# A change to a kernel

A Trainium2 kernel in Tile. Each change is traced through the code before it is run; then its result is given, and at the end why.

## The inputs

From the reference program:

~~~python
kernel_name = 'mk_gnn_preln_d1_gnn_r8_851e41'
_drawn_inputs = setup_inputs
def setup_inputs(seed: int=0):
    np.random.seed(seed)
    _w = jnp.asarray
    def _rec_inputs():
        import jax
        import jax.numpy as jnp
        _gk = jax.random.key(seed)
        x = -0.000202 + 1 * jax.random.normal(jax.random.fold_in(_gk, 1), (12500, 128), jnp.float32)
        src = jax.random.randint(jax.random.fold_in(_gk, 2), (200000,), 0, 12500, jnp.int32)
        dst = jnp.minimum((12500 * jax.random.uniform(jax.random.fold_in(_gk, 3), (200000,)) ** 2.0).astype(jnp.int32), 99999)
        _o = jnp.argsort(dst, stable=True)
        src = src[_o]
        dst = dst[_o]
        edge_attr_64 = 0.000155561 + 1.00019 * jax.random.normal(jax.random.fold_in(_gk, 11), (200000, 64), jnp.float32)
        return (x, src, dst, edge_attr_64)
    x, src, dst, edge_attr_64 = _rec_inputs()
    def _L0_gnn_setup():
        import jax, jax.numpy as jnp
        import numpy as np
        N_NODES, N_EDGES = (6250, 75000)
        NODE_DIM, EDGE_DIM = (128, 64)
        H, HD = (4, 32)
        key = jax.random.key(seed)
        k = jax.random.split(key, 6)
        node_features = jax.random.normal(k[0], (N_NODES, NODE_DIM), jnp.float32)
        edge_indices = jax.random.randint(k[1], (2, N_EDGES), 0, N_NODES, jnp.int32)
        edge_features = jax.random.normal(k[2], (N_EDGES, EDGE_DIM), jnp.float32)
        W_node = jax.random.normal(k[3], (H * HD, NODE_DIM), jnp.float32) / np.sqrt(NODE_DIM).astype(np.float32)
        W_edge = jax.random.normal(k[4], (H * HD, EDGE_DIM), jnp.float32) / np.sqrt(EDGE_DIM).astype(np.float32)
        a = jax.random.normal(k[5], (H, 3 * HD), jnp.float32)
        return {'node_features': node_features, 'edge_indices': edge_indices, 'edge_features': edge_features, 'W_node': W_node, 'W_edge': W_edge, 'a': a}
    _L0_gnn_all = _L0_gnn_setup()
    _L0_gnn_in = {k: v for k, v in _L0_gnn_all.items() if k in ('W_node', 'W_edge', 'a')}
    del _L0_gnn_all
    return {'x': x, 'src': src, 'dst': dst, 'edge_attr_64': edge_attr_64, 'L0_gnn_W_node': _L0_gnn_in['W_node'], 'L0_gnn_W_edge': _L0_gnn_in['W_edge'], 'L0_gnn_a': _L0_gnn_in['a']}
def setup_inputs(seed=0):
    import zlib
    import numpy as np
    out = dict(_drawn_inputs(seed))
    spreads = {}
    factors = {}
    for name, (base, spread) in spreads.items():
        noise = np.random.default_rng([zlib.crc32(name.encode()), seed]).standard_normal(out[name].shape)
        drawn = base * np.exp(spread * noise) if base else spread * noise
        out[name] = jnp.asarray(drawn.astype(out[name].dtype))
    for name, factor in factors.items():
        out[name] = (out[name] * factor).astype(out[name].dtype)
    return out
~~~

## The kernel

This version passes the check below. Parts that the changes do not touch are left out, as marked.

~~~python
# ... lines 1 to 4 stand in the diff
from concourse.masks import make_identity
from concourse._compat import with_exitstack
F32 = mybir.dt.float32
BF16 = mybir.dt.bfloat16
I32 = mybir.dt.int32
AF = mybir.ActivationFunctionType
OP = mybir.AluOpType
AX = mybir.AxisListType
P = 128
H, HD = 4, 32
HW = HD + 1
D = H * HD
# ... lines 17 to 19 left out
R_CNT, R_SRC, ROW = H * HW, H * HW + 1, H * HW + 5
J = 4
GE = J * P
NE = GE - 1
WIDE, NARROW = 112, 80
QG = 4
SBG = 16
PIECES = 3
SIDE = PIECES * H
NODE_T = 9
AT_ONCE = 4
RAW, MORE = 4, 2
QUADS = 8
ROWS_FROM, ROWS_AHEAD, ROW_BUFS = 6, 7, 3
# ... lines 34 to 40 stand in the diff
    return [(i, min(step, total - i)) for i in range(0, total, step)]
def class_of(q):
    return next(c[1:] for c in CLASSES if c[0] is None or q < c[0])
def node_windows(G):
    return [(q, g0 + i, k) for q, (g0, m) in enumerate(blocks(G, QG))
            for i, k in blocks(m, class_of(q)[0])]
@with_exitstack
def kernel_body(
    ctx: ExitStack,
    tc: tile.TileContext,
# ... lines 51 to 65 left out
):
# ... lines 67 to 69 left out
    G = dst_rows.shape[0]
    assert x.shape[0] >= max(NP, N + PARTS * WIDE) and x.shape[1] == D == P
    assert PARTS * WIDE >= QG * NARROW
    consts = ctx.enter_context(tc.tile_pool(name="consts", bufs=1))
    dram = ctx.enter_context(tc.tile_pool(name="dram", bufs=1, space=bass.MemoryType.DRAM))
    table = dram.tile([NP, ROW], F32, name="table")
    side = dram.tile([NP, SIDE], BF16, name="side")
    ident = consts.tile([P, P], F32, name="ident")
    make_identity(nc, ident)
# ... lines 79 to 83 left out
    lane = consts.tile([P, WIDE], F32, name="lane")
    nc.gpsimd.iota(lane, pattern=[[1, WIDE]], base=0, channel_multiplier=0,
                   allow_small_or_imprecise_dtypes=True)
    ones = consts.tile([P, P], F32, name="ones")
    nc.vector.memset(ones, 1.0)
    srci = consts.tile([P, G, J], I32, name="srci")
    slot = consts.tile([P, G, J], F32, name="slot")
    all_windows = node_windows(G)
    W = len(all_windows)
    windows_in = {}
    for w, (q, _, _) in enumerate(all_windows):
# ... lines 95 to 102 left out
    quads = blocks(G, QG)
    nq = len(quads)
    first_fold = nq - FOLDS
    g_fold = quads[first_fold][0]
    assert class_of(first_fold) == (1, NARROW)
    raw = RAW
# ... lines 109 to 111 left out
    ga_all = consts.tile([P, QUADS, QG, J, ROW], F32, name="ga")
    GA, GATHERED = {}, set()
# ... lines 114 to 124 left out
    def gather(q, rows, width, lo, hi):
        g0, m = quads[q]
        ga = GA[q] = ga_all[:, q % QUADS]
# ... lines 128 to 140 left out
    def together(*steps):
        steps = list(steps)
        while steps:
            steps = [st for st in steps if next(st, steps) is not steps]
    by_tile = lambda d, t0, T: d.rearrange("(p t) c -> p t c", p=P)[:, t0:t0 + T, :]
    with tc.manual_schedule():
        nc.sync.dma_start(srci[:, :g_raw], src_by_edge[:, :g_raw])
        GATHERED.update(range(raw))
        early = [(q, i) for q in range(raw + 1) for i in range(raws(q))]
        for _ in range(AT_ONCE):
# ... lines 151 to 224 left out
        def converted(q, psum, turn_pool, copy):
            ga = GA[q]
# ... lines 227 to 255 left out
        raw_pool = ctx.enter_context(tc.tile_pool(name="raw", bufs=2))
        load = ctx.enter_context(tc.tile_pool(name="load", bufs=3))
        EA, DB, PW = {}, {}, {}
# ... lines 259 to 261 left out
        def fetch_features(q):
            g0, m = quads[q]
            ea = EA[q] = load.tile([P, QG, 2, P], F32, name="ea")
            nc.sync.dma_start(ea[:, :m], edge_t[:, g0:g0 + m])
        def fetch_targets(q):
            g0, m = quads[q]
# ... lines 268 to 273 left out
        ) as node_ps, tc.tile_pool(name="index", bufs=1) as index, tc.tile_pool(
            name="index_ps", bufs=1, space=bass.MemoryType.PSUM
        ) as index_ps:
# ... lines 277 to 318 left out
            ends = [3, 6]
# ... lines 320 to 332 left out
            def node_scaled(b):
                if b < len(sets):
                    HN[b] = node.tile([P, NODE_T, D], F32, name="hn", bufs=2)
                    yield from scaled(HN[b], XT.pop(b), sets[b][1], *MV.pop(b))
            waiting = []
            def turn_nodes(b, t1, m, row):
                hT_ps = node_ps.tile([P, 512], F32, name="hT_ps")
                hT_ps = hT_ps[:, 0:3 * P].rearrange("p (t e) -> p t e", e=P)
                for t in range(m):
                    nc.tensor.transpose(hT_ps[:, t, :], HN[b][:, t1 + t, :], ident)
                hT = node.tile([P, 3, P], F32, name="hT")
                nc.vector.tensor_copy(hT[:, :m, :], hT_ps[:, :m, :])
                waiting.append((b, t1, m, hT, row))
            def node_values():
                b, t1, m, hT, row = waiting.pop(0)
# ... lines 348 to 360 left out
            def pieces():
                tp = node.tile([P, NT, PIECES, H], BF16, name="tp", bufs=1)
                for k in range(PIECES):
                    nc.vector.tensor_copy(tp[:, :, k, :], tgt)
                    if k < PIECES - 1:
# ... lines 366 to 370 left out
            together(node_statistics(0))
            together(node_statistics(1), node_scaled(0))
            index_steps = indexed()
            norm_raw = several(1, raw_statistics(raw_pool, 0), raw_scaled(0))
            step, steps = 0, sum(-(-T // 3) for T in sizes) - 9
            for b, (t0, T) in enumerate(sets):
                load_nodes(b + 4)
                if b >= len(sets) - 3 and b - len(sets) + 3 < min(2, nq):
# ... lines 379 to 383 left out
                for t1, m in blocks(T, 3):
# ... lines 385 to 387 left out
                    next(later, None)
                    next(soon, None)
                    while n_early - len(early) < min(step * n_early // steps + 1, n_early):
                        gather_early()
                    step += 1
                    if 4 <= b < 8:
                        next(index_steps, None)
                    if b >= len(sets) - 5:
                        next(norm_raw, None)
                together(later, soon)
            assert not early
            node_values()
            pieces()
# ... lines 401 to 407 stand in the diff
        q0 = sum(supers[-1]) if supers else 0
# ... lines 409 to 414 stand in the diff
        XW, LG, AT, U, DR = {}, {}, {}, {}, {}
        const_ps = ps.tile([P, 512], F32, name="const_ps")
        lane_ps, node_ps = const_ps[:, 0:WIDE], const_ps[:, WIDE:WIDE + W]
        share_ps, *sums_ps = [
            const_ps[:, at:at + n * QG * H].rearrange("p (g j h) -> p g j h", g=QG, h=H)
            for at, n in ((WIDE + W, 1), (512 - 2 * QG * J * H, J), (512 - QG * J * H, J))]
        share_ps = share_ps[:, :, 0, :]
        assert WIDE + W + QG * H + 2 * QG * J * H <= 512
        nc.vector.tensor_copy(lane_ps, lane)
        nc.vector.tensor_copy(node_ps, node_at)
        tops = consts.tile([1, H, len(supers) + 1], F32, name="tops")
        nc.vector.memset(tops, 0.0)
        def groups(s):
            q0, m = supers[s]
            g0 = quads[q0][0]
            return g0, quads[q0 + m - 1][0] + quads[q0 + m - 1][1] - g0
        U8 = mybir.dt.uint8
        def windows(of, size, w, n, engine=mybir.EngineType.SP):
# ... lines 433 to 438 left out
        due = {"weights": [], "inputs": [], "results": []}
        def issue(*kinds, all_of=False):
            for kind in kinds:
                for _ in range(len(due[kind]) if all_of else min(1, len(due[kind]))):
                    nc.sync.dma_start(*due[kind].pop(0))
        def fetch_windows(q):
            w, n = windows_in[q]
            span = class_of(q)[1]
            pw = PW[q] = load.tile([P, QG, SIDE], BF16, name="pw")
            at = windows(base_side, 2 * SIDE, w, n)
            due["weights"] += [(as_bytes(pw[:span, i, :]), rows_at(side, at[i], 2 * SIDE, span))
                               for i in range(n)]
        ROWS = {}
        inputs = work.tile([P, 4, QG, D], F32, name="inputs", bufs=1)
        nc.vector.memset(inputs[0:1], 0.0)
        nodes_at = lambda d, at: rows_at(d, at, 4 * D, PARTS * WIDE).rearrange(
            "(b p) c -> p b c", p=WIDE)
        def fetch_inputs(q):
            w, n = windows_in[q]
            span = class_of(q)[1]
            xw = XW[q] = inputs[:, q % 4]
            if q >= first_fold:
                at = ROWS[q] = windows(base_row, 4 * D, w, 1)
                due["inputs"].append((as_bytes(xw[1:1 + WIDE, 0:PARTS, :]), nodes_at(x, at[0])))
                return
            at = ROWS[q] = windows(base_row, 4 * D, w, n)
            due["inputs"] += [(as_bytes(xw[1:1 + span, i, :]), rows_at(x, at[i], 4 * D, span))
                              for i in range(n)]
        def fetch(q):
# ... lines 468 to 470 left out
            if q not in GATHERED:
                GATHERED.add(q)
                gather(q, table, ROW, raws(q), quads[q][1])
        def fetch_rows(s):
            g0, m = groups(s)
            dr = DR[s] = turned.tile([SBG * H, NE + 2], I32, name="dr", bufs=2)
            nc.sync.dma_start(dr[0:H * m, :],
                              dst_rows[g0:g0 + m, :].unsqueeze(0).to_broadcast([H, m, NE + 2]))
        def open_logits(q):
            if q == supers[of_quad[q]][0]:
                fetch_rows(of_quad[q])
            if q + 2 < nq:
                fetch(q + 2)
            AT[q] = work.tile([P, QG, GE], BF16, name="at")
            LG[q] = ps.tile([P, QG, J, PIECES, H], F32, name="lg")
        def logits(q, i):
            g0, m = quads[q]
            if i >= m:
                return
            ea, db, at, lg = EA[q], DB[q], AT[q], LG[q]
            k, span = class_of(q)
            w0 = windows_in[q][0]
            sw = PW[q][:span, i // k, :]
            nc.vector.tensor_tensor(
                at[:span, i, :],
                node_ps[:span, w0 + i // k:w0 + i // k + 1].to_broadcast([span, GE]),
                db[:span, i, :], op=OP.is_equal)
            for w in range(2):
                for j in (2 * w, 2 * w + 1):
                    nc.tensor.matmul(lg[:, i, j].rearrange("p k h -> p (k h)"),
                                     at[:span, i, j * P:(j + 1) * P], sw,
                                     start=i + j == 0, stop=False, skip_group_check=True)
                nc.tensor.matmul(lg[:, i, 2 * w:2 * w + 2, 0, :], ea[:, i, w, :], wblk,
                                 start=False, stop=True, skip_group_check=True)
        ST = {}
        def add_pieces(q):
            if q not in ST:
                m = quads[q][1]
# ... lines 509 to 511 left out
        def add_sources(q):
            s = of_quad[q]
            g0, m = quads[q]
            s0, sm = groups(s)
            if s not in U:
                U[s] = turned.tile([P, J, SBG * H], F32, name="U", bufs=2)
            u = U[s][:, :, 0:sm * H].rearrange("p j (h g) -> p g j h", h=H)[:, g0 - s0:g0 - s0 + m]
            add_pieces(q)
            nc.vector.tensor_tensor(u, ST.pop(q)[:, :m], GA[q][:, :m, :, R_SRC:R_SRC + H], op=OP.add)
            for kept in (EA, DB, PW, AT, LG):
                del kept[q]
        class acc_pool:
            @staticmethod
# ... lines 525 to 535 stand in the diff
            dr = DR.pop(s)
            earlier = dr[:R, 0:NE + 1]
            if 0 < s < len(supers) - 1:
                before_ps = ps.tile([P, GE], F32, name="t_ps")
                nc.scalar.copy(before_ps[:R], earlier)
                earlier = before_ps[:R]
            kp = KP[s] = turned.tile([SBG * H, GE + 1], F32, name="kp")
            nc.vector.tensor_tensor(kp[:R, 1:GE + 1], dr[:R, 1:NE + 2], earlier,
                                    op=OP.is_equal)
        def softmax(s):
            g0, m = groups(s)
            R = m * H
            kp = KP.pop(s)
            same, same_next = kp[:R, 1:GE], kp[:R, 2:GE + 1]
            if s == len(supers) - 1:
                add_pieces(state["logits"])
                yield
            flush()
            u = U.pop(s)
            t_ps = ps.tile([P, GE], F32, name="t_ps")
            for j in range(J):
                nc.tensor.transpose(t_ps[:R, j * P:(j + 1) * P], u[:, j, :R], ident)
            low = turned.tile([P, NE], F32, name="low")
# ... lines 559 to 562 left out
            run = turned.tile([SBG * H, GE], F32, name="run")
            nc.vector.memset(run[:R, 0:1], 0.0)
            run_e = run[:R, 1:GE]
            final = s == len(supers) - 1
            if not final:
                nc.scalar.copy(low[:R], att)
            yield
            raw = run_e if final else att
            nc.vector.tensor_tensor_scan(raw, same, att, initial=0.0, op0=OP.mult, op1=OP.max)
            nc.vector.tensor_tensor_scan(raw[:, ::-1], same_next[:, ::-1], raw[:, ::-1],
                                         initial=0.0, op0=OP.mult, op1=OP.max)
            if final:
                nc.scalar.copy(low[:R], att)
            two = turned.tile([SBG * H, 2], F32, name="two")
            for k, at in enumerate((GE - 1, 1)):
                nc.vector.tensor_copy(two[:R, k:k + 1], raw[:, at - 1:at])
            ex_ps = ps.tile([P, 2 * J * SBG * H], F32, name="ex_ps", bufs=2)
            other = ex_ps[:, J * SBG * H:]
            row_ps = other[0:1, 0:2 * R].rearrange("o (k h g) -> o k h g", k=2, h=H)
            for k in range(2):
                nc.tensor.matmul(other[0:1, k * R:(k + 1) * R], two[:R, k:k + 1], ident[:R, :R],
                                 start=True, stop=True)
            yield
            ends = turned.tile([1, 2, H, SBG + 1], F32, name="ends")
            nc.vector.tensor_copy(ends[:, 0, :, 0], tops[:, :, s])
            nc.vector.memset(ends[:, 1, :, m], 0.0)
            for h in range(H):
                nc.vector.tensor_tensor_scan(ends[:, 0, h, 1:m + 1], thru[:, g0:g0 + m],
                                             row_ps[:, 0, h, :], initial=tops[:, h, s:s + 1],
                                             op0=OP.mult, op1=OP.max)
                nc.vector.tensor_tensor_scan(
                    ends[:, 1, h, 0:m][:, ::-1], thru_back[:, g0:g0 + m][:, ::-1],
                    row_ps[:, 1, h, :][:, ::-1], initial=0.0, op0=OP.mult, op1=OP.max)
            nc.vector.tensor_copy(tops[:, :, s + 1], ends[:, 0, :, m])
            into = turned.tile([1, 2, SBG * H], F32, name="into")
            for k in range(2):
                nc.vector.tensor_copy(into[:, k, :R].rearrange("o (h g) -> o h g", h=H),
                                      ends[:, k, :, k:k + m])
            fac = turned.tile([1, H], F32, name="fac", bufs=2)
            nc.vector.tensor_tensor(fac, ends[:, 0, :, 0], ends[:, 1, :, 0], op=OP.max)
            nc.vector.tensor_tensor(fac, ends[:, 0, :, 0], fac, op=OP.subtract)
            nc.scalar.activation(fac, fac, AF.Exp)
            col_ps = other[0:R, 2 * R:2 * R + 2]
# ... lines 606 to 613 stand in the diff
            nc.vector.tensor_tensor_scan(att, same, raw, initial=col[:R, 0:1], op0=OP.mult,
                                         op1=OP.max)
            top = att
            nc.vector.tensor_tensor_scan(top[:, ::-1], same_next[:, ::-1], att[:, ::-1],
                                         initial=col[:R, 1:2], op0=OP.mult, op1=OP.max)
            ex = turned.tile([SBG * H, GE], F32, name="ex")
            nc.vector.memset(ex[:R, 0:1], 0.0)
            nc.vector.tensor_tensor(ex[:R, 1:GE], low[:R], top, op=OP.subtract)
            nc.scalar.activation(ex[:R, 1:GE], ex[:R, 1:GE], AF.Exp)
            nc.vector.scalar_tensor_tensor(run_e, same_next, 0.0, top,
                                           op0=OP.is_equal, op1=OP.mult)
            yield
            for j in range(J):
                nc.tensor.transpose(ex_ps[:, j * SBG * H:j * SBG * H + R], ex[:R, j * P:(j + 1) * P],
                                    ident[:R, :R])
            other = acc_pool.tile([P, 512], F32, name="acc")
# ... lines 630 to 638 stand in the diff
            nc.vector.memset(xs[:, :, 0:m], 1.0)
            nc.scalar.copy(xs[:, :, m:m + R], top_ps)
            XS[s] = ex_ps[:, 0:J * SBG * H].rearrange("p (j r) -> p j r", j=J), xs, fac
            yield
        ROW_TILES = {}
        def loaded_by_row(engine, kind, a_quad, j):
            chunks = [(q, i) for q, i, c in by_row if c == j]
            arrived = [tc.alloc_semaphore(f"rows_{j}_{b}") for b in range(ROW_BUFS)]
            def sources_of(q, i):
                e = (quads[q][0] + i) * GE + j * P
# ... lines 649 to 653 left out
            for k, (q, i) in enumerate(chunks):
                at_row = work.tile([1, P], I32, name=f"at_row{j}")
                nc.vector.tensor_scalar(at_row, of, float(4 * ROW), None, op0=OP.mult)
                to = work.tile([P, ROW], F32, name=f"by_row{j}", bufs=ROW_BUFS)
                for p in range(P):
# ... lines 659 to 666 left out
                    tc.add_to_no_dep_group(f"rows{q}_{i}_{j}", row.ins)
# ... lines 668 to 670 left out
        def load_rows(steps, q, n):
            for _ in range(n if q >= (ROWS_FROM if steps is by_scalar else SYNC_FROM) else 0):
                next(steps, None)
        def take_rows(q):
            for i, j in [at[1:] for at in by_row if at[0] == q]:
                to, arrived, count = ROW_TILES.pop((q, i, j))
                nc.scalar.wait_ge(arrived, count)
                taken = nc.scalar.copy(GA[q][:, i, j, :], to)
                tc.declare_no_dep(taken.ins, group=f"rows{q}_{i}_{j}",
                                  reason="a semaphore counts the rows of this chunk")
                tc.declare_fence(taken.ins, group=f"rows{q}_{i}_{j}")
        by_scalar = loaded_by_row(nc.scalar, mybir.EngineType.Activation, *scalar_rows)
        next(by_scalar)
        by_sync = loaded_by_row(nc.sync, mybir.EngineType.SP, *sync_rows)
        next(by_sync)
# ... lines 686 to 697 stand in the diff
        def carried_in(q, i, ga, fc):
            if not quads[q][0] + i:
                return
            before = state["before"]
            into = ga[0:1, i, 0, 0:R_CNT + 1]
            if fc is None:
                nc.scalar.copy(into, before[0:1, 0:R_CNT + 1])
            else:
                nc.vector.tensor_tensor(
                    into[:, 0:H * HW].rearrange("p (h w) -> p h w", w=HW),
                    before[0:1, 0:H * HW].rearrange("p (h w) -> p h w", w=HW),
                    fc.unsqueeze(2).to_broadcast([1, H, HW]), op=OP.mult)
                nc.scalar.copy(into[:, R_CNT:], before[0:1, R_CNT:R_CNT + 1])
        def complete_window(q, i, ga, hot, pt, acc, fc):
            carry(q, i, ga, hot, acc, fc, True)
            load_rows(by_scalar, q, BEHIND_COUNT + BEHIND_SUMS)
            summed(q, i, pt, acc, None)
        def summed(q, i, pt, acc, bank):
            k, span = class_of(q)
            state["before"] = acc
            if k > 1:
                den = work.tile([P, H], F32, name="den_of")
                nc.scalar.activation(den[:1 + span], acc[:, R_SRC:R_SRC + H], AF.Exp, scale=-1.0)
                divisions.append((q, None, den, i // k, bank))
                return
            nc.scalar.copy(pt[:1 + span, i, :], acc)
            parts = (2,) if first_fold - 2 <= q < first_fold else ()
            if i + 1 in parts or i == windows_in[q][1] - 1:
                lo = max([at for at in parts if at <= i], default=0)
                den = work.tile([P, QG, H], F32, name="den")
                nc.scalar.activation(den[:1 + span, lo:i + 1, :],
                                     pt[:1 + span, lo:i + 1, R_SRC:R_SRC + H], AF.Exp, scale=-1.0)
                divisions.append((q, pt, den, lo, i + 1))
        HOT, RES = {}, {}
        hot_all = work.tile([P, 3, QG, J, 1 + WIDE], F32, name="hot", bufs=1)
        def marks(q):
# ... lines 734 to 745 stand in the diff
                val, val, weight.unsqueeze(3).to_broadcast([P, J, H, HW]), op=OP.mult)
# ... lines 747 to 756 stand in the diff
            s0, sm = groups(s)
            ga = GA.pop(q)
            heads = lambda t: t[:, :, 0:sm * H].rearrange("p j (h g) -> p j h g", h=H)
# ... lines 760 to 781 stand in the diff
                    acc = bank[0:1 + span, 0:ROW]
                    fc = fac if g == s0 else None
                carried = new and g > 0
                for j in range(1 if carried else 0, J):
                    nc.tensor.matmul(acc, hot[:, i, j, 0:1 + span], ga[:, i, j, :],
                                     start=new and j == (1 if carried else 0), stop=i % k > 1 and i % k == k - 1 and j == J - 1)
                complete(new)
                if k == 1:
                    begun.append((q, i, ga, hot, pt, acc, fc))
                if i % k == 1:
                    carry(q, i - 1, ga, hot, acc, fc, k == 2)
                if i == m - 1:
# ... lines 794 to 800 stand in the diff
                yield
        SHIFT = {}
        for a in range(first_fold, nq):
            SHIFT[a] = ga_all[:, (a + 2) % QUADS].rearrange("p g j r -> p (g j r)")[
                :, 0:QG * PARTS * (1 + WIDE)].rearrange("p (g b c) -> p g b c", b=PARTS, c=1 + WIDE)
        rel = consts.tile([P, FOLDS, QG, PARTS], F32, name="rel")
        least = consts.tile([P, 1], F32, name="least")
        def relative():
            nc.vector.scalar_tensor_tensor(least, ident[:, 0:1], -float(PAD), part,
                                           op0=OP.mult, op1=OP.add)
            for q in range(first_fold, nq):
                w, n = windows_in[q]
                to = rel[:, q - first_fold, :n]
                nc.vector.tensor_tensor(to[:, :, 0], node_at[:, w:w + n],
                                        node_at[:, w:w + 1].to_broadcast([P, n]), op=OP.subtract)
                for b in range(PARTS)[::-1]:
                    nc.vector.tensor_scalar(to[:, :, b], to[:, :, 0], least, -1.0 - b * WIDE,
                                            op0=OP.add, op1=OP.add)
                yield
        def shifts(q, i):
            to = SHIFT[q][:1 + NARROW, i]
            R = 1 + NARROW
            nc.vector.memset(to[:, :, 0:1], 0.0)
            nc.vector.tensor_copy(to[:, 0, 0:1], ident[:R, 0:1])
            nc.vector.tensor_tensor(
                to[:, :, 1:1 + WIDE], lane_ps[:R].unsqueeze(1).to_broadcast([R, PARTS, WIDE]),
                rel[:R, q - first_fold, i].unsqueeze(2).to_broadcast([R, PARTS, WIDE]),
                op=OP.is_equal)
        def folded():
            s = len(supers) - 1
            s0, sm = groups(s)
            ex, xs, fac = XS[s]
            heads = lambda t: t[:, :, 0:sm * H].rearrange("p j (h g) -> p j h g", h=H)
            beside = xs[:, :, 0:sm * (H + 1)].rearrange("p j (h g) -> p g j h", g=sm)
            order = [(q, i) for q in range(first_fold, nq) for i in range(quads[q][1])]
            rows = {q: GA.pop(q) for q in range(first_fold, nq)}
# ... lines 837 to 844 stand in the diff
                    carried_in(first_fold, 0, rows[first_fold], fac if g_fold == s0 else None)
            while divisions:
                divide(*divisions.pop(0))
            banks, accs, pts = {}, {}, {}
            def chunks(q, i):
                bank = ps.tile([P, 512], F32, name="acc", bufs=3)
                accs[q, i] = bank[0:1 + NARROW, 0:ROW]
                for j in range(0 if i else 1, J):
                    nc.tensor.matmul(accs[q, i], HOT[q][:, i, j, 0:1 + NARROW], rows[q][:, i, j, :],
                                     start=j == (0 if i else 1), stop=i > 0 and j == J - 1)
            def copied(q, i):
                if q not in pts:
                    pts[q] = work.tile([P, QG, ROW], F32, name="pt", bufs=3)
                nc.scalar.copy(pts[q][:1 + NARROW, i], accs.pop((q, i)))
            def fold(q, i, last):
                new = q not in banks
# ... lines 861 to 867 stand in the diff
            def shares(q):
                acc = banks[q][0:1 + WIDE, 0:PARTS * ROW].rearrange("p (b r) -> p b r", r=ROW)
                state["before"] = banks[q]
                den = work.tile([P, QG, H], F32, name="den")[:1 + WIDE, 0:PARTS]
                nc.scalar.activation(den, acc[:, :, R_SRC:R_SRC + H], AF.Exp, scale=-1.0)
                return q, acc, den
            def finish(q, acc, den):
                R = 1 + WIDE
                val = acc[:, :, 0:H * HW].rearrange("p b (h w) -> p b h w", w=HW)
                nc.vector.scalar_tensor_tensor(
                    den, acc[:, :, R_CNT:R_CNT + 1].to_broadcast([R, PARTS, H]), float(E), den,
# ... lines 879 to 882 left out
                res = work.tile([P, QG, D], F32, name="res")[:R, 0:PARTS]
                nc.vector.tensor_tensor(
                    res.rearrange("p b (h d) -> p b h d", d=HD), val[:, :, :, 0:HD],
                    den.unsqueeze(3).to_broadcast([R, PARTS, H, HD]), op=OP.mult)
                nc.vector.tensor_tensor(res, res, XW[q][:R, 0:PARTS], op=OP.add)
                due["results"].append((nodes_at(out, ROWS[q][0]), as_bytes(res[1:R])))
                issue("results", all_of=True)
            waits = []
            for q in range(first_fold, nq):
                g0, m = quads[q]
                for i in range(m):
                    chunks(q, i)
                    if i == min(1, m - 1):
                        if q > first_fold:
                            carried_in(q, 0, rows[q], fac if g0 == s0 else None)
                        nc.tensor.matmul(accs[q, 0], HOT[q][:, 0, 0, 0:1 + NARROW], rows[q][:, 0, 0, :],
# ... lines 899 to 911 left out
            finish(*shares(nq - 1))
        def divide_range(q, den, at, acc):
            issue("results", all_of=True)
            span = class_of(q)[1]
            R = 1 + span
# ... lines 917 to 919 left out
            nc.vector.scalar_tensor_tensor(
                den, acc[:, R_CNT:R_CNT + 1].to_broadcast([R, H]), float(E), den,
# ... lines 922 to 925 left out
            nc.vector.tensor_tensor(
                product.rearrange("p (h d) -> p h d", d=HD), val[:, :, 0:HD],
                den.unsqueeze(2).to_broadcast([R, H, HD]), op=OP.mult)
            if not at:
                RES[q] = work.tile([P, QG, D], F32, name="res")
            res = RES[q][:R, at]
            nc.vector.tensor_tensor(res, product, XW[q][:R, at], op=OP.add)
            due["results"].append((rows_at(out, ROWS[q][at], 4 * D, span), as_bytes(res[1:R])))
        def divide(q, pt, den, lo, hi):
            if pt is None:
                return divide_range(q, den, lo, hi)
            issue("results", *(["inputs"] if q == first_fold - 1 else []), all_of=True)
            span = class_of(q)[1]
            n, R = hi - lo, 1 + span
            xw = XW[q][:R, lo:hi]
            pt = pt[:R, lo:hi]
            den = den[:R, lo:hi]
            val = pt[:, :, 0:H * HW].rearrange("p g (h w) -> p g h w", w=HW)
            nc.vector.scalar_tensor_tensor(
                den, pt[:, :, R_CNT:R_CNT + 1].to_broadcast([R, n, H]), float(E), den,
                op0=OP.subtract, op1=OP.mult)
            nc.vector.scalar_tensor_tensor(den, den, -1.0, val[:, :, :, HD],
                                           op0=OP.mult, op1=OP.add)
            nc.vector.reciprocal(share_ps[0:R, :n, :], den)
            if not lo:
                RES[q] = work.tile([P, QG, D], F32, name="res")
            res = RES[q][:R, lo:hi]
            nc.vector.tensor_tensor(
                res[:, :n, :].rearrange("p g (h d) -> p g h d", d=HD), val[:, :, :, 0:HD],
                share_ps[0:R, :n, :].unsqueeze(3).to_broadcast([R, n, H, HD]), op=OP.mult)
            nc.vector.tensor_tensor(res[:, :n, :], res[:, :n, :], xw, op=OP.add)
            due["results"] += [(rows_at(out, ROWS[q][lo + i], 4 * D, span),
                                as_bytes(res[1:R, i, :])) for i in range(n)]
            if q >= first_fold - 2:
                issue("results", all_of=True)
        def all_logits(q):
            flush()
            open_logits(q)
# ... lines 964 to 970 stand in the diff
                    issue("weights", all_of=True)
                    fetch_targets(q + 2)
                load_rows(by_sync, q, BEHIND_LOGITS)
                yield
            state["logits"] = q
        def flush():
            if "logits" in state:
                add_sources(state.pop("logits"))
        def late(q, copy=nc.scalar.copy):
            return [converted(q, acc_pool, work, copy)]
        def continued():
            carried = turned.tile([SBG * H, GE], F32, name="run")[0:1, 0:G]
            nc.vector.memset(carried, 0.0)
            begin = 0
            for k in sorted({c[1] for c in CLASSES}, reverse=True):
                until = max(g + n for q, g, n in all_windows
                            if class_of(q)[0] == k and q < first_fold)
                nc.vector.tensor_copy(carried[:, begin:until:k], cont[:, begin:until:k])
                begin = until
            nc.vector.tensor_copy(carried[:, g_fold:G:QG], cont[:, g_fold:G:QG])
            yield
            nc.vector.tensor_scalar(slot[0:1, :, 0], carried, -1.0, None, op0=OP.add)
# ... lines 993 to 998 left out
        def normed(q):
            return several(2, raw_statistics(raw_pool, q), raw_scaled(q))
        def checked():
            yield from relative()
            bad = turned.tile([1, 2, W], F32, name="bad")
# ... lines 1004 to 1011 left out
            for at, _, span in CLASSES:
                until = next((w for w in range(W) if at is not None and all_windows[w][0] >= at), W)
                for k, most in enumerate((span - 1, span)):
# ... lines 1015 to 1018 left out
            fell = turned.tile([P, -(-G // P)], F32, name="fell")
            nc.vector.memset(fell, 0.0)
            for k, (g0, n) in enumerate(blocks(G, P)):
                rows = turned.tile([P, NE + 1], I32, name="rows")
                nc.scalar.dma_start(rows[:n], dst_rows[g0:g0 + n, 0:NE + 1])
                yield
                falls = turned.tile([P, NE], F32, name="low")
# ... lines 1026 to 1031 left out
            nc.tensor.matmul(fell_ps, ones[:, 0:1], fell, start=True, stop=True)
            worst = turned.tile([1, 3], F32, name="worst")
# ... lines 1034 to 1041 left out
        with tc.manual_schedule():
            for q in range(min(2, nq)):
                fetch(q)
                issue("weights", all_of=True)
            on_vector = nc.vector.tensor_copy
            assert supers[0] == (0, 2) and supers[1] == (2, 2)
            held = [(q, i) for q in range(raw, min(QUADS, nq)) for i in range(raws(q), quads[q][1])]
            GATHERED.update(range(raw, QUADS))
            def some(*numbers):
                for n in numbers:
                    for _ in range(min(n, len(held))):
                        held_gather(*held.pop(0), table, ROW)
                    yield
            together(some(2, 0, 1, 0, 1), *late(0, on_vector), normed(1),
                     continued())
            together(some(1, 0, 1, 0, 1), *late(1, on_vector), all_logits(0), normed(2))
            together(some(0, 0, 1), all_logits(1), raw_statistics(raw_pool, 3))
            check_steps = checked()
            for s, (q0, m) in enumerate(supers):
                ahead = list(range(q0 + m, sum(supers[s + 1]))) if s + 1 < len(supers) else []
# ... lines 1062 to 1090 stand in the diff
                    together(check_steps)
                if s < 2:
                    complete()
                for a in ahead:
                    together(all_logits(a))
                if not s:
                    together(*late(3))
            folded()
    with tc.If(redo > 0):
        tile_any_order(tc, x[0:NP], src, dst, edge_t, table, side, wblk, ident, part, out[0:NP], by_tile,
                       E)
@with_exitstack
def tile_any_order(ctx, tc, x, src, dst, edge_t, table, side, wblk, ident, part, out, by_tile, E):
# ... lines 1104 to 1106 left out
    pool = ctx.enter_context(tc.tile_pool(name="any", bufs=1))
    psum = ctx.enter_context(tc.tile_pool(name="any_ps", bufs=1, space=bass.MemoryType.PSUM))
    dram = ctx.enter_context(tc.tile_pool(name="any_dram", bufs=1, space=bass.MemoryType.DRAM))
# ... lines 1110 to 1126 left out
    with tc.For_i(0, EP // (2 * P), 1) as pair:
        eT = pool.tile([P, 1, P], F32, name="any_eT")
        nc.sync.dma_start(eT, pairs[:, bass.ds(pair, 1), :])
        lg = psum.tile([P, 2, H], F32, name="any_lg")
        nc.tensor.matmul(lg, eT[:, 0, :], wblk, start=True, stop=True)
        for c in range(2):
# ... lines 1133 to 1139 left out
            ga = pool.tile([P, ROW], F32, name="any_ga")
            tg = pool.tile([P, SIDE], BF16, name="any_tg")
            st = pool.tile([P, ROW], F32, name="any_st")
            for o, i, ix in ((ga, table, si), (tg, side, di),
# ... lines 1144 to 1148 left out
            nc.tensor.transpose(dT, dfl.to_broadcast([P, P]), ident)
            same = pool.tile([P, P], F32, name="any_same")
            nc.vector.tensor_tensor(same, dT, dfl.to_broadcast([P, P]), op=OP.is_equal)
            att = pool.tile([P, H], F32, name="any_att")
            nc.vector.tensor_tensor(att, lg[:, c, :], ga[:, R_SRC:R_SRC + H], op=OP.add)
            for k in range(PIECES):
# ... lines 1155 to 1166 left out
            ex = pool.tile([P, 2, H], F32, name="any_ex")
# ... lines 1168 to 1174 left out
            sums = psum.tile([P, ROW], F32, name="any_sums")
# ... lines 1176 to 1212 left out
def laid_out(x, src, dst, edge, w_node, w_edge, a):
    import numpy as np
    N, E = x.shape[0], src.shape[0]
    G = -(-E // NE)
# ... lines 1217 to 1225 left out
    before = np.concatenate([minus, places[:-1, -1]])
    after = np.concatenate([places[1:, 1], minus])
    ends = np.stack([places[:, 1], np.concatenate([places[:-1, -1], dst[-1:]])])
    at = np.array([(g, g + k - 1) for _, g, k in node_windows(G)])
# ... lines 1230 to 1232 left out
    for g0, m in blocks(G, QG)[-FOLDS:]:
        of_group[1, g0:g0 + m] = ends[1, g0 + m - 1]
    ends = np.concatenate([ends.ravel(), of_group.ravel(), of_window.ravel()])
# ... lines 1236 to 1255 left out
def kernel(**inputs):
# ... lines 1257 to 1263 left out
    for name, v in laid_out(*[_np.asarray(inputs[n]) for n in _INS]).items():
        v = _np.ascontiguousarray(v)
        arrays[f"in_{name}_dram"] = v
        args.append(nc.dram_tensor(f"in_{name}_dram", v.shape, _mybir.dt.from_np(v.dtype), kind="ExternalInput").ap())
    N, E = inputs["x"].shape[0], inputs["src"].shape[0]
    args.append(nc.dram_tensor("out_0_dram", arrays["in_x_dram"].shape, _mybir.dt.float32, kind="ExternalOutput").ap())
# ... lines 1270 to 1273 left out
~~~

## The check

Each version is built for the chip and then run in the instruction-level simulator with its race detector on. The run must end, and the outputs must be finite and agree with the reference within bounds. A version can fail by a data race, a semaphore race, a deadlock, NaN or inf, wrong values, a read of memory that it has not written, or a refusal by the build. The simulator fills memory that was never written with NaN and refuses most reads of bytes that still belong to an earlier tile. Tile gives a tile its slot at its first write; tiles of one tag take their slots in the order in which the code first writes them, while other ready work may be reordered; a deadlock over slots is found when the kernel is built.

## Change 1, to the kernel above

~~~diff
--- before.py
+++ after.py
@@ -1,4 +1,5 @@
 from contextlib import ExitStack
+from itertools import chain
 import concourse.bass as bass
 import concourse.tile as tile
 from concourse import mybir
@@ -34,7 +35,7 @@
 BEHIND_COUNT, BEHIND_SUMS, BEHIND_QUAD = 5, 1, 4
 SYNC_FROM, BEHIND_LOGITS, BEHIND_HOT = 2, 3, 2
 CLASSES = (22, 4, NARROW), (36, 4, WIDE), (75, 2, WIDE), (None, 1, NARROW)
-FOLDS, PARTS, FREE = 2, 3, 3
+FOLDS, PARTS = 1, 3
 SETS = max(NODE_T, QG * J)
 PAD = 1 << 20
 def blocks(total, step):
@@ -401,7 +402,7 @@
             together(index_steps)
             together(norm_raw)
     per = SBG // QG
-    ends = [2, 2], [3, 3, 2, 2, 2, 2]
+    ends = [2, 2, 3], [3, 3, 2, 2, 1]
     amid = max(nq - sum(ends[0]) - sum(ends[1]), 0)
     supers = []
     for m in ends[0] + [n for _, n in blocks(amid, per)] + ends[1]:
@@ -409,6 +410,7 @@
         supers += [(q0, min(m, nq - q0))] if q0 < nq else []
     of_quad = {q: s for s, (q0, m) in enumerate(supers) for q in range(q0, q0 + m)}
     assert sorted(of_quad) == list(range(nq))
+    assert [m for _, m in supers[-3:]] == [2, 2, FOLDS] and quads[-1][1] == QG
     with tc.tile_pool(name="work", bufs=2) as work, \
             tc.tile_pool(name="turned", bufs=1) as turned, \
             tc.tile_pool(name="ps", bufs=1, space=bass.MemoryType.PSUM) as ps:
@@ -525,11 +527,6 @@
             def tile(shape, dtype, name):
                 return ps.tile(shape, dtype, name=name, bufs=3)
         XS, XE = {}, {}
-        def run_on(n):
-            unread = ps.tile([P, QG, J, PIECES, H], F32, name="lg")
-            unread = unread.rearrange("p i j k h -> p (i j k h)")[:, 0:P]
-            for _ in range(n):
-                nc.tensor.matmul(unread, ident, ones, start=True, stop=True)
         KP = {}
         def keeps(s):
             R = groups(s)[1] * H
@@ -606,8 +603,6 @@
             for k in range(2):
                 nc.tensor.matmul(col_ps[:, k:k + 1], into[:, k, :R], ones[0:1, 0:1],
                                  start=True, stop=True)
-            if s == len(supers) - 1:
-                run_on(12)
             yield
             col = turned.tile([SBG * H, 2], F32, name="col")
             nc.vector.tensor_copy(col[:R], col_ps)
@@ -630,9 +625,8 @@
             top_ps = other[:, 512 - J * SBG * H:].rearrange("p (j r) -> p j r", j=J)[:, :, 0:R]
             for j in range(J):
                 nc.tensor.transpose(top_ps[:, j, :], run[:R, j * P:(j + 1) * P], ident[:R, :R])
-            if final:
-                run_on(2)
-                XE[s] = turned.tile([P, J, SBG * H], F32, name="xe")
+            if s >= len(supers) - 2:
+                XE[s] = turned.tile([P, J, SBG * H], F32, name="xe", bufs=2)
                 nc.scalar.copy(XE[s][:, :, 0:R],
                                ex_ps[:, 0:J * SBG * H].rearrange("p (j r) -> p j r", j=J)[:, :, 0:R])
             xs = turned.tile([P, J, SBG * (H + 1)], F32, name="xs", bufs=2)
@@ -686,12 +680,14 @@
         begun, divisions = [], []
         state = {}
         def complete(window=True):
-            division = divisions.pop(0) if divisions else None
+            division = divisions.pop(0) if divisions and "hold" not in state else None
             if begun and window:
                 complete_window(*begun.pop())
             if division:
                 divide(*division)
         def carry(q, i, ga, hot, acc, fc, stop):
+            if not quads[q][0] + i:
+                return
             carried_in(q, i, ga, fc)
             nc.tensor.matmul(acc, hot[:, i, 0, 0:acc.shape[0]], ga[:, i, 0, :], start=False,
                              stop=stop)
@@ -734,12 +730,24 @@
             g0, m = quads[q]
             hot = hot_all[:, q % 3]
             nc.scalar.copy(hot[:, :m, :, 0], is_last[:, g0:g0 + m, :])
-            if q >= first_fold - 1:
-                for i in range(0 if q >= first_fold else 1, m):
-                    for j in range(J):
-                        nc.gpsimd.tensor_scalar(hot[:, i, j, 1:1 + NARROW], lane[:, 0:NARROW],
-                                                slot[:, g0 + i, j:j + 1], None, op0=OP.is_equal)
             return hot
+        def mark(q, i, hot):
+            span = class_of(q)[1]
+            nc.vector.tensor_tensor(
+                hot[:, i, :, 1:1 + span],
+                lane_ps[:, 0:span].unsqueeze(1).to_broadcast([P, J, span]),
+                slot[:, quads[q][0] + i, :].unsqueeze(2).to_broadcast([P, J, span]), op=OP.is_equal)
+        def marked():
+            complete()
+            for q in range(first_fold - 2, nq):
+                hot = marks(q)
+                for i in range(quads[q][1]):
+                    mark(q, i, hot)
+                    yield
+                    if divisions:
+                        divide(*divisions.pop(0))
+                        yield
+                HOT[q] = hot
         def weighed(engine, ga, i, weight):
             val = ga[:, i, :, 0:H * HW].rearrange("p j (h w) -> p j h w", w=HW)
             engine.tensor_tensor(
@@ -747,10 +755,9 @@
         def sums(q):
             for a in range(q + 1 if q else 0, min(q + 2, first_fold)):
                 fetch_inputs(a)
-            if q == first_fold - 1:
+            if q == first_fold - 2:
                 for a in range(first_fold, nq):
                     fetch_inputs(a)
-            if q == first_fold - 2:
                 issue("inputs", all_of=True)
             g0, m = quads[q]
             s = of_quad[q]
@@ -760,22 +767,19 @@
             ex, xs, fac = XS[s]
             k, span = class_of(q)
             pt = work.tile([P, QG, ROW], F32, name="pt", bufs=3) if k == 1 else None
-            hot = HOT.pop(q) if q in HOT else marks(q)
+            early = q in HOT
+            hot = HOT.pop(q) if early else marks(q)
             beside = xs[:, :, 0:sm * (H + 1)].rearrange("p j (h g) -> p g j h", g=sm)
             nc.scalar.copy(ga[:, :m, :, R_CNT:R_SRC + H], beside[:, g0 - s0:g0 - s0 + m])
             for i in range(m):
                 g = g0 + i
-                if q == first_fold - 1 and i == 1:
-                    for a in range(first_fold, nq):
-                        HOT[a] = marks(a)
                 if first_fold - 4 <= q < first_fold - 4 + FOLDS:
                     shifts(q + 4, i)
-                weighed(nc.vector, ga, i, heads(ex)[:, :, :, g - s0])
-                if q < first_fold - 1 or not i:
-                    nc.vector.tensor_tensor(
-                        hot[:, i, :, 1:1 + span],
-                        lane_ps[:, 0:span].unsqueeze(1).to_broadcast([P, J, span]),
-                        slot[:, g, :].unsqueeze(2).to_broadcast([P, J, span]), op=OP.is_equal)
+                on_gpsimd = early and (q, i) > (first_fold - 2, 1)
+                weighed(nc.gpsimd if on_gpsimd else nc.vector, ga, i,
+                        heads(XE[s] if on_gpsimd else ex)[:, :, :, g - s0])
+                if not early:
+                    mark(q, i, hot)
                 new = i % k == 0
                 if new:
                     bank = ps.tile([P, 512], F32, name="acc", bufs=3)
@@ -794,7 +798,7 @@
                     load_rows(by_scalar, q + 1, BEHIND_QUAD)
                 if k > 1 and i % k == k - 1:
                     summed(q, i, pt, acc, bank)
-                issue("inputs", "results", *(["inputs"] * 3 if q == first_fold - 1 else []))
+                issue("inputs", "results")
                 if k > 1:
                     load_rows(by_scalar, q, BEHIND_COUNT + BEHIND_SUMS)
                 load_rows(by_sync, q, BEHIND_HOT)
@@ -837,8 +841,9 @@
             for q, ga in rows.items():
                 g0, m = quads[q]
                 nc.scalar.copy(ga[:, :m, :, R_CNT:R_SRC + H], beside[:, g0 - s0:g0 - s0 + m])
+            complete()
             for q, i in order:
-                on_gpsimd = q == nq - 1 and i < FREE
+                on_gpsimd = (q, i) == order[-1]
                 weighed(nc.gpsimd if on_gpsimd else nc.vector, rows[q], i,
                         heads(XE[s] if on_gpsimd else ex)[:, :, :, quads[q][0] + i - s0])
                 if (q, i) == order[min(1, len(order) - 1)]:
@@ -861,7 +866,7 @@
                 if new:
                     banks[q] = (ps.tile([P, 512], F32, name="t_ps") if q == nq - 1 else
                                 ps.tile([P, 512], F32, name="ex_ps", bufs=2))
-                for b in range(PARTS):
+                for b in range((i * NARROW + NARROW - 1) // WIDE + 1):
                     nc.tensor.matmul(banks[q][0:1 + WIDE, b * ROW:(b + 1) * ROW],
                                      SHIFT[q][:1 + NARROW, i, b], pts[q][:1 + NARROW, i],
                                      start=new and b == 0, stop=last, skip_group_check=True)
@@ -964,7 +969,7 @@
             take_rows(q)
             for i in range(QG):
                 logits(q, i)
-                if i == 0 and q == sum(supers[of_quad[q]]) - 1:
+                if i == 0 and q == sum(supers[of_quad[q]]) - 1 and q < first_fold:
                     keeps(of_quad[q])
                 issue("weights")
                 if i == QG - 1 and q + 2 < nq:
@@ -1062,29 +1067,43 @@
                 now, ahead = ahead[:1], ahead[1:]
                 beside = [sums(q0 - 1)] if s not in (0, 2) else [] if s else late(2) + [raw_scaled(3)]
                 beside += late(raw) if s == 1 else []
+                if s == len(supers) - 2:
+                    beside = [marked()]
                 turned_stage = softmax(s)
                 if s == len(supers) - 1:
+                    state["hold"] = True
+                    keeps(s)
+                    older = chain(sums(q0 - 2), sums(q0 - 1))
+                    next(older)
                     next(turned_stage)
                     next(turned_stage)
                     redo = nc.values_load(flag[0:1, 0:1], min_val=0, max_val=1)
-                    next(beside[0])
+                    next(older)
                     next(turned_stage)
+                    next(older)
                     next(turned_stage)
-                    next(beside[0])
+                    next(older)
                     next(turned_stage)
-                    next(beside[0])
+                    divide(*divisions.pop(0))
+                    next(older)
                     next(turned_stage)
+                    divide(*divisions.pop(0))
+                    next(older)
                     next(turned_stage)
-                    next(beside[0])
-                    complete()
-                    beside, turned_stage = [], iter(())
+                    beside, turned_stage = [older], iter(())
                 if not s:
                     beside.insert(0, some(1, 1, 1, 1, 1, len(held)))
-                together(*beside, *map(all_logits, now), turned_stage)
+                if s == len(supers) - 2:
+                    together(turned_stage, *map(all_logits, now), *beside)
+                else:
+                    together(*beside, *map(all_logits, now), turned_stage)
                 assert not held
-                for k in range(m if s == 1 else 0 if s == len(supers) - 1 else m - 1):
+                for k in range(m if s == 1 else 0 if s >= len(supers) - 2 else m - 1):
                     now, ahead = ahead[:1], ahead[1:]
-                    together(sums(q0 + k), *map(all_logits, now), *([] if s else [normed(raw)]))
+                    several_sums = [sums(q0 + k)]
+                    if s == len(supers) - 3:
+                        several_sums.append(sums(q0 + k + 1))
+                    together(chain(*several_sums), *map(all_logits, now), *([] if s else [normed(raw)]))
                     if s > 4:
                         next(check_steps, None)
                 if s == len(supers) - 2:
~~~

### Trace

1. The diff, in order.
- `chain` is imported.
- `FOLDS` goes 2 to 1 and `FREE` goes.
- `ends` becomes `[2, 2, 3], [3, 3, 2, 2, 1]`, with a new assert.
- `run_on` (tag `lg`) and both calls go.
- `XE` is made for the last two supers, `bufs=2`.
- `complete` obeys `state["hold"]`.
- `carry` returns early for group 0.
- `marks` loses its GpSimd loop; `mark` and `marked` fill `hot_all` on VectorE.
- `sums` takes `HOT` early, weighs some chunks on GpSimd and fetches the fold's inputs at `first_fold - 2`.
- `folded` adds `complete()`, and `fold` writes fewer `b`.
- `keeps` is skipped for the fold quad in `all_logits`.
- The loop for the last three supers is rewritten.

2. Numbers. E = 200000 and NE = 511 give G = 392, so nq = 98 with a full last quad, first_fold = 97 and g_fold = 388. The heads sum to 7 and the tails to 11, so amid = 80, twenty supers of 4. There are 28 supers, as before. The tail is (87,3), (90,3), (93,2), (95,2), (97,1), so the new assert holds. `supers[0]` and `supers[1]` are still (0,2) and (2,2). W = 22+14+78+92 = 206, and 112+206+16+128 = 462 ≤ 512.

3. Does the 3-quad third super break the `ga_all` rotation? `all_logits(q)` gathers q+2 into the slot of q-6.
- At s=2 (q0=4), logits 7 writes slot 1 and logits 8 writes slot 2, with sums 1 and 2 already written. Logits 10 writes slot 4, after sums(4).
- In steady state logits(q0+4) runs beside sums(q0-1): quad q+2 replaces q-6, whose last carry comes no later than the first `complete` of sums(q-5), ahead of the logits in `together`.
- In the tail, 93 runs with sums 89, 94 with 90, 95 with 92 and 96 with 93. The lag never exceeds the 5 of the steady state, so `take_rows` is asked no earlier relative to `load_rows`. The row counts are left out.

4. `SHIFT[97]` uses slot (97+2)%8 = 3, quad 91's. `shifts(97, i)` runs in sums(93); sums(91) ended in super 24. `rel` comes from `relative()`, the first part of `check_steps`, which advances from s=5.

5. s=26. `together(turned_stage, all_logits(97), marked())`: softmax(26) pops `KP[26]`, made in logits(96), and its `flush()` runs `add_sources(96)` before `U.pop(26)`. Could logits(97) disturb `kp` (one buffer) or `t_ps`? `q < first_fold` skips its `keeps`; `keeps(27)` is called at s=27 after softmax(26) is all written, reading `DR[27]`. Being the last super, it does not take `t_ps`.

6. `marked()` first completes (94,3), then fills `hot_all` slots 95%3=2, 96%3=0, 97%3=1. Slot 1 was quad 94's, whose last carry matmul has just been written. The width 1+80 matches the later reads `0:1 + span` and `0:1 + NARROW`; column 0 comes from `marks`. `mark` has one PSUM input (`lane_ps`) and one SBUF input (`slot`), legal on VectorE. 94's division is taken by the `if divisions` lines.

7. s=27, does a pop meet an empty list? Seven `next(turned_stage)` calls stood there before as well; only six yields are printed, so one lies in left-out lines. The `older` steps are (95,0), (95,1), (95,2), (95,3), divide, (96,0), divide, (96,1). Window (95,1) completes in step (95,2) and adds (95,0..2), since `parts` is `(2,)`. Hold keeps `complete` from taking it, so the first pop finds it. Window (95,3) completes in step (96,0) and adds (95,2..4) for the second pop. Then `together(older)` gives (96,2), which adds (96,0..2), and (96,3). `folded` calls `complete()`, adding (96,2..4), and `while divisions` empties both though hold stays set.

8. Slots. `den` has two: 95a is divided before 95b is written, and 96a and 96b together fill two before the drain and before `shares`. `pt` has three, for 95, 96, 97. The `acc` order is y0..y3, z0, z1, softmax(27), z2, z3. z1 takes y3's slot while y3 is `before`, and its reader, `carried_in` for z0, is written after z1's first matmuls. Is that a cycle? That reader is a ScalarE copy that needs y3 finished and ga weighed, nothing of z1, so PE waits on ScalarE and not the reverse. The old middle supers had that shape too, with softmax's `acc` between quads. The `ex_ps` of softmax(27) takes the slot of super 25, last read in sums(94).

9. GpSimd. `on_gpsimd` holds for (95,2), (95,3), (96,0..3). It reads `XE[26]` in SBUF, written over `0:R` with R = 32, and `heads` takes `sm*H` = 32. The Trainium skill (PSUM page) bars GpSimd from PSUM; the `ex` view in PSUM goes only to VectorE. `XE[27]`, R = 16, serves (97,3). `bufs=2` keeps both, for 1 KiB per partition more; the whole SBUF total cannot be formed.

10. `XW`: quad 97 uses slot 1, formerly 93's, whose division is popped in step (94,1). Inputs for 97 are queued and issued in sums(95), long before `finish`. Quad 96 is fetched there as well, in four windows. Results leave in the order 95, 96, 97.

11. `fold`: the counts of `b` for i=0..3 are 1, 2, 3, 3 (79//112, 159//112, 239//112, 319//112, plus 1). Is a skipped block ever unwritten? Block 1 first arrives at i=1 and block 2 at i=2, both before `shares`. The Trainium skill (PSUM page) says a `first_mm` matmul clears the bits of the whole bank on its quadrants; i=0, b=0 writes 113 rows, all four quadrants, so these later first writes overwrite. Dropped blocks hold only zeros as long as window i starts at most 80·i nodes after the first; part of that check (`span - 1, span`) is left out, with a fallback through `redo`.

12. `carry` for group 0: its own loop starts at j=0 because `carried` is false, so the old carry added chunk 0 a second time. The early return removes a duplicate. The accumulation still stops at i=3, j=3.

13. `carried_in(97, 0)` follows the new `complete()`, so `before` is window (96,3), and `fac` of super 27 applies because g_fold = s0 = 388. Removing `run_on` takes away no wait that another read needs; `unread` had no reader.

14. No fault is found. The riskiest new access is the z1 and z2 reuse of `acc` around softmax(27), closed by `nc.scalar.copy(into, before[0:1, 0:R_CNT + 1])`, which does not depend on the new window. Left over are the SBUF total and the hidden lines. The forecast is a pass.

Verdict before the run: it passes the check (chance of passing: 83 in 100).

### Result

The version passed the check.

## Why change 1 passed

A near version deadlocked:

~~~text
DeadlockException: Deadlock detected!
Tile kp_29502 (needed by I-29503, InstTensorTensor from kernel.py::540) is waiting for a slot of tag 'kp' (without tag= or offset=, a tile's tag is its name) of pool 'turned' (bufs=1); all of that tag's slots are held by kp_29346.
If the tiles on a line above must be live at the same time, raise bufs= for their tag or give some of them another tag.
  line 1288, in kernel: with _tile.TileContext(nc) as tc:
~~~

From that version to this one:

~~~diff
--- before.py
+++ after.py
@@ -970,5 +970,5 @@
             for i in range(QG):
                 logits(q, i)
-                if i == 0 and q == sum(supers[of_quad[q]]) - 1:
+                if i == 0 and q == sum(supers[of_quad[q]]) - 1 and q < first_fold:
                     keeps(of_quad[q])
                 issue("weights")
@@ -1073,4 +1073,5 @@
                 if s == len(supers) - 1:
                     state["hold"] = True
+                    keeps(s)
                     older = chain(sums(q0 - 2), sums(q0 - 1))
                     next(older)
~~~

The easiest place to break is the one-buffer tag `kp`. Super 27 is now the single quad 97, so its last quad is also its first, and `all_logits(97)` runs in the same `together` as `softmax(26)`.

In the near version, `if i == 0 and q == sum(supers[of_quad[q]]) - 1:` also holds for q = 97. `keeps(27)` then writes a new `kp` after only the first step of `softmax(26)`. The scans that read `KP[26]` through `same` and `same_next` come after a later `yield`, on the same VectorE queue. The new write waits for a slot whose last readers stand behind it. The message fits: `kp_29502`, needed by an `InstTensorTensor`, waits while `kp_29346` holds the slot. These are likely supers 27 and 26, since the message does not name them.

This version adds `and q < first_fold` and calls `keeps(s)` at s = 27, when all of `softmax(26)` has been written and before `softmax(27)` pops `KP[27]`. The older kernel was safe because super 27 held quads 96 and 97, and 97 ran after that `together`. The rule, that a slot is released after all its accessors, comes from the code order and the message.

On a chip. No chip run of this version is shown, and a pass in the simulator leaves that open.

The trace in hindsight. Step 5 decided it: it named `kp (one buffer)` and closed it with `keeps(27)` at s=27.

Step 8 is false in "z1 takes y3's slot". In its own order with three buffers, y3 and z0 are still held when z1 is first written, so it takes y2's slot; softmax(27) takes y3's. z2 then takes softmax(27)'s slot, last read by the ScalarE copy to `xs`, and z3 takes z0's, so of these four none is written before the old tile's last reader. Step 14 repeats z1.

Step 7 inferred a seventh yield from left-out lines. Steps 3, 9 and 11 left row counts, the SBUF total and part of the fallback check unseen. The pass settles these for the simulator and this input.

To carry over. When a regrouping makes one work item both first and last of its stage, check whether a single-buffer tile is now written before the previous tile's later-written readers on the same queue.
